# A change to a kernel

A Trainium2 kernel in raw Bass. Each change is traced through the code before it is run; then its result is given, and at the end why.

## The inputs

The reference program's inputs, by name, type and shape:

~~~text
r_dense_features: float32 [512, 128]
ids: int32 [512, 26]
tbl_0: float32 [1250, 128]
tbl_1: float32 [1000, 128]
tbl_2: float32 [1250, 128]
tbl_3: float32 [1250, 128]
tbl_4: float32 [12500, 128]
tbl_5: float32 [1250, 128]
tbl_6: float32 [125000, 128]
tbl_7: float32 [1000, 128]
tbl_8: float32 [12500, 128]
tbl_9: float32 [1250, 128]
tbl_10: float32 [1250, 128]
tbl_11: float32 [1250, 128]
tbl_12: float32 [12500, 128]
tbl_13: float32 [1000, 128]
tbl_14: float32 [12500, 128]
tbl_15: float32 [12500, 128]
tbl_16: float32 [1000, 128]
tbl_17: float32 [12500, 128]
tbl_18: float32 [1250, 128]
tbl_19: float32 [1000, 128]
tbl_20: float32 [1250, 128]
tbl_21: float32 [1000, 128]
tbl_22: float32 [12500, 128]
tbl_23: float32 [1000, 128]
tbl_24: float32 [1250, 128]
tbl_25: float32 [1000, 128]
W_top1: float32 [607, 512]
b_top1: float32 [512]
W_top2: float32 [512, 256]
b_top2: float32 [256]
W_top3: float32 [256, 1]
~~~

## The kernel

This version passes the check below.

~~~python
from contextlib import ExitStack
import numpy as np
import concourse.bass as bass
from concourse import mybir
F32 = mybir.dt.float32
F32R = mybir.dt.float32r
I32 = mybir.dt.int32
ALU = mybir.AluOpType
ACT = mybir.ActivationFunctionType
TABLES = 26
FEATURES = TABLES + 1
SLOTS = 32
COLUMNS = 14
PAIR_PARTS = 4
HOT = (0, 2, 3, 1, 7, 13, 16, 19, 21, 23, 25)
HOT_PARTS = (10, 10, 10, 8, 8, 8, 8, 8, 8, 8, 8)
STEPS = ((0, 8, 2), (0, 0, 8), (1, 8, 2), (1, 0, 8), (2, 8, 2), (2, 0, 8)) + tuple((n, 0, 8) for n in range(3, len(HOT)))
STEP_PARTS = 8
GATHERED = tuple(i for i in range(TABLES) if i not in HOT)
UNIT, BLOCK = 32, 64
TOGETHER = 4
GROUPS = len(GATHERED) // TOGETHER
SINGLE = len(GATHERED) % TOGETHER
UNITS_PER_TILE = 4
PASSES = 1 + UNITS_PER_TILE
GATHERS = PASSES * GROUPS
TURN_EARLY = {5 + p: p for p in range(9)}
EARLY = len(TURN_EARLY)
WARM = (4, 4, 4, 2)
FEATURE_OF = (0, *(1 + i for i in HOT), *(1 + i for i in GATHERED))
def pair_places():
    for k in range(4):
        for g in range(SLOTS):
            for i in range(PAIR_PARTS):
                c = 4 * i + k
                if g >= FEATURES or c >= COLUMNS:
                    yield 32 * k + g, i, None, False
                elif c + 1 <= g <= c + 13:
                    yield 32 * k + g, i, (c, g), False
                elif c + COLUMNS < FEATURES and g != c + COLUMNS:
                    yield 32 * k + g, i, (min(g, c + COLUMNS), max(g, c + COLUMNS)), True
                else:
                    yield 32 * k + g, i, None, False
FREE_ROWS = ((27, 5, 0, 4), (59, 5, 0, 4), (91, 5, 0, 3), (123, 3, 0, 3), (64, 64, 3, 1))
def dense_places():
    return [(p, i) for row, rows, part, parts in FREE_ROWS for p in range(row, row + rows) for i in range(part, part + parts)]
def pieces():
    whole = [(n * BLOCK, BLOCK) for n in range(7)]
    return whole + [(7 * BLOCK, UNIT), (7 * BLOCK + UNIT, UNIT)]
PIECES = pieces()
def pieces_through(sample):
    return sum(first + count <= sample for first, count in PIECES)
def pass_of(u):
    return PASSES * (u // UNITS_PER_TILE) + 1 + u % UNITS_PER_TILE
def dlrm_program(nc, ids, gathered_tables, hot_ids, hot_tables, dense_t, w_pairs, w_again, w2, columns, last_rows, late_rows, y):
    dim, batch = dense_t.shape
    P = 128
    tiles, units, blocks = batch // P, batch // UNIT, batch // BLOCK
    tile_blocks, quads = P // BLOCK, BLOCK // 4
    hidden1, hidden2 = w_pairs.shape[2], w2.shape[1]
    n1, n2 = hidden1 // P, hidden2 // P
    n_hot = len(HOT)
    table_ring, ids_ring, rows_ring = 5, 5, 9
    passes = tiles * PASSES
    n_steps = len(STEPS)
    hot_list = [(n, c) for n, (of, first, count) in enumerate(STEPS) for c in range(count)]
    act_share = [i for i, (n, c) in enumerate(hot_list) if c == 5]
    assert GROUPS == SINGLE == 3 and hidden1 == 512 and 1 + n_hot + len(GATHERED) == FEATURES
    with ExitStack() as ctx:
        def sbuf(name, shape, dt=F32):
            return ctx.enter_context(nc.sbuf_tensor(name, shape, dt))
        def psum(name, shape):
            return ctx.enter_context(nc.psum_tensor(name, shape, F32))
        def sem(name):
            return ctx.enter_context(nc.semaphore(name))
        ids_sb = sbuf("ids_sb", [P, tiles + 1, GATHERS], I32)
        row_at = sbuf("row_at", [P, tiles, GATHERS], I32)
        rows = sbuf("rows", [P, rows_ring, GROUPS, dim])
        dense_sb = sbuf("dense_sb", [P, batch])
        features_t = sbuf("features_t", [P, batch, SLOTS])
        pairs = sbuf("pairs", [P, 2, 2, PAIR_PARTS, P])
        late_sb = sbuf("late_sb", [P, PAIR_PARTS], I32)
        w_pairs_sb = sbuf("w_pairs_sb", [P, PAIR_PARTS, hidden1])
        w_again_sb = sbuf("w_again_sb", [P, PAIR_PARTS, hidden1])
        w2_sb = sbuf("w2_sb", [P, n1, hidden2])
        b1_sb = sbuf("b1_sb", [P, n1])
        last_rows_sb = sbuf("last_rows_sb", [P, 2, hidden2])
        hidden1_t = sbuf("hidden1_t", [P, n1, P])
        biased2 = sbuf("biased2", [P, hidden2])
        weighed2 = sbuf("weighed2", [P, 2, hidden2])
        ones = sbuf("ones", [1, P])
        y_columns = sbuf("y_columns", [P, tiles])
        y_rows = sbuf("y_rows", [tiles, P])
        ident = sbuf("ident", [P, P])
        row_ids = sbuf("row_ids", [P, 2, max(HOT_PARTS)])
        hot_ids_sb = sbuf("hot_ids_sb", [P, ids_ring, batch], I32)
        table_sb = sbuf("table_sb", [P, table_ring, STEP_PARTS * dim])
        table_hi = sbuf("table_hi", [P, 3, STEP_PARTS * dim], F32R)
        table_lo = sbuf("table_lo", [P, 3, STEP_PARTS * dim], F32R)
        distance = sbuf("distance", [P, 2, batch])
        one_hot = sbuf("one_hot", [P, 2, STEP_PARTS, batch], F32R)
        turn_ps = psum("turn_ps", [P, 2, 512])
        gram_ps = psum("gram_ps", [P, 2, quads, 2 * SLOTS])
        layer1_ps = psum("layer1_ps", [P, 512])
        layer2_ps = psum("layer2_ps", [P, 512])
        ids_in, dense_in, rows_found = sem("ids_in"), sem("dense_in"), sem("rows_found")
        hot_ids_in = [sem(f"hot_ids_in{n}") for n in range(n_hot)]
        hot_in = [sem(f"hot_in{n}") for n in range(n_steps)]
        weights_in, pair_weights_in = sem("weights_in"), sem("pair_weights_in")
        w_summed, start_zeroed = sem("w_summed"), sem("start_zeroed")
        ones_made = sem("ones_made")
        ident_zeroed, ident_made, row_ids_made = sem("ident_zeroed"), sem("ident_made"), sem("row_ids_made")
        hi_made, hi_banked, lo_made, distance_made = sem("hi_made"), sem("hi_banked"), sem("lo_made"), sem("distance_made")
        one_hot_dve, one_hot_act = sem("one_hot_dve"), sem("one_hot_act")
        step_used, hot_placed = sem("step_used"), sem("hot_placed")
        dense_joined = [sem(f"dense_joined{t}") for t in range(tiles)]
        rows_in = [sem(f"rows_in{p}") for p in range(passes)]
        first_ids_in = sem("first_ids_in")
        last_rows_in = sem("last_rows_in")
        turned, placed = sem("turned"), sem("placed")
        dense_placed = sem("dense_placed")
        gram_done, pairs_act, pairs_dve, folded = sem("gram_done"), sem("pairs_act"), sem("pairs_dve"), sem("folded")
        layer1_done, layer1_out = sem("layer1_done"), sem("layer1_out")
        layer2_done, layer2_biased = sem("layer2_done"), sem("layer2_biased")
        y_out, y_turned, y_copied, y_stored = sem("y_out"), sem("y_turned"), sem("y_copied"), sem("y_stored")
        n_pair_loads, n_other_loads = 2, 4
        first_gathered = 1 + n_hot
        flat_features = features_t[:, :, :].rearrange("p b s -> p (b s)")
        def samples_of(p):
            t, h = p // PASSES, p % PASSES - 1
            return (t * P, P) if h < 0 else (t * P + h * UNIT, UNIT)
        def pass_columns(p):
            first, size = samples_of(p)
            slots_of = slice(first_gathered, first_gathered + SINGLE) if size == P else slice(first_gathered + SINGLE, FEATURES)
            return features_t[:, first:first + size, slots_of]
        def turned_pass(p):
            first, size = samples_of(p)
            return turn_ps[:, p % 2, 0:P * GROUPS].rearrange("p (b s) -> p b s", b=size)
        last_turned = turn_ps[:, passes % 2, 0:UNIT * TOGETHER].rearrange("p (b s) -> p b s", s=TOGETHER)
        def pair_block(n, j, k):
            count = len(range(k, COLUMNS, 4))
            first, size = PIECES[n]
            b, nq = first % P + j, size // 4
            at = 2 * COLUMNS * (j % 2)
            src = gram_ps[32 * j:32 * j + FEATURES, n % 2, 0:nq, at:at + 2 * COLUMNS].rearrange("p q (h c) -> p q h c", h=2)
            src = src[:, :, :, k:k + 4 * (count - 1) + 1:4].rearrange("p q h i -> p h i q")
            return pairs[32 * k:32 * k + FEATURES, first // P % 2, :, 0:count, b:b + 4 * (nq - 1) + 1:4], src
        def quadrants_of_act(n):
            return (0,) if n == 7 else (0, 1)
        def hot_bank(n):
            return gram_ps[:, (n + n_hot) % 2, 0:quads // 2, :].rearrange("p q c -> p (q c)")
        banks = [layer1_ps[:, :], layer2_ps[:, :], gram_ps[:, 0, quads // 2:, :].rearrange("p q c -> p (q c)")]
        banked = [(n, c, min(count - c, 4)) for n, (of, first, count) in enumerate(STEPS) for c in range(0, count, 4)]
        def banked_before(n):
            return len([at for at in banked if at[0] < n])
        def columns_of(c, count):
            return slice(c * dim, (c + count) * dim)
        def row_id(n, c):
            of, first, count = STEPS[n]
            return row_ids[:, int(HOT_PARTS[of] != STEP_PARTS), first + c:first + c + 1]
        def last_of_table(n):
            return n + 1 == n_steps or STEPS[n + 1][0] != STEPS[n][0]
        def steps_through(table):
            return len([at for at in STEPS if at[0] <= table])
        def one_hot_at(i):
            n, c = hot_list[i]
            return one_hot[:, n % 2, c, :]
        def parts_made(n, of_act):
            return len([i for i, (m, c) in enumerate(hot_list) if m < n and (i in act_share) == of_act])
        layer1_at = [layer1_ps[:, m * P:(m + 1) * P] for m in range(n1)]
        layer2_at = [layer2_ps[:, h * hidden2:(h + 1) * hidden2] for h in range(2)]
        spare = gram_ps[:, 1, quads // 2:quads // 2 + 2, :].rearrange("p q c -> p (q c)")
        last_layer1_at = [layer1_ps[:, 0:P], turn_ps[:, 0, 0:P], turn_ps[:, 1, 0:P], spare]
        y_rows_at = layer1_ps[0:tiles, P:2 * P]
        def table_of(n):
            of, first, count = STEPS[n]
            at = (sum(HOT_PARTS[:of]) + first) * dim
            return hot_tables[:, at:at + count * dim]
        with nc.Block() as block:
            @block.sync
            def _(sp):
                sp.dma_start(ids_sb[:, 0:2, :], ids[:, 0:2, :]).then_inc(first_ids_in, 16)
                for n, (of, first, count) in enumerate(STEPS):
                    if n == 2:
                        sp.wait_ge(hot_in[0], 16)
                    if of != STEPS[n - 1][0] or n == 0:
                        if of >= ids_ring:
                            sp.wait_ge(one_hot_dve, parts_made(steps_through(of - ids_ring), False))
                            sp.wait_ge(one_hot_act, parts_made(steps_through(of - ids_ring), True))
                        sp.dma_start(hot_ids_sb[:, of % ids_ring, :], hot_ids[of:of + 1, :].broadcast_to([P, batch])).then_inc(hot_ids_in[of], 16)
                    if n >= table_ring:
                        sp.wait_ge(lo_made, banked_before(n - table_ring + 1))
                    if n >= 2:
                        sp.dma_start(table_sb[:, n % table_ring, 0:count * dim], table_of(n)).then_inc(hot_in[n], 16)
                    if n == 3:
                        sp.dma_start(ids_sb[:, 2:, :], ids[:, 2:, :]).then_inc(ids_in, 16)
                sp.dma_start(dense_sb[:, :], dense_t).then_inc(dense_in, 16)
                sp.dma_start(w_pairs_sb[:, :, :], w_pairs).then_inc(pair_weights_in, 16)
                sp.dma_start(w_again_sb[:, :, :], w_again).then_inc(pair_weights_in, 16)
                sp.dma_start(w2_sb[:, :, :], w2.rearrange("(c p) n -> p c n", p=P)).then_inc(weights_in, 16)
                sp.dma_start(last_rows_sb[:, :, :], last_rows.broadcast_to([P, 2, hidden2])).then_inc(weights_in, 16)
                sp.dma_start(b1_sb[:, :], columns).then_inc(weights_in, 16)
                sp.dma_start(late_sb[:, :], late_rows).then_inc(weights_in, 16)
                def join_dense(t):
                    at = 0
                    for row, rows, part, parts in FREE_ROWS:
                        sp.dma_start(pairs[row:row + rows, t % 2, 0, part:part + parts, :],
                                     dense_t[at:at + rows * parts, t * P:(t + 1) * P].rearrange("(r i) b -> r i b", i=parts)
                                     ).then_inc(dense_joined[t], 16)
                        at += rows * parts
                sp.wait_ge(start_zeroed, 4)
                join_dense(0)
                join_dense(1)
                for t in range(tiles - 2):
                    sp.wait_ge(layer1_done, (t + 1) * n1)
                    join_dense(t + 2)
                sp.wait_ge(y_copied, 1)
                sp.dma_start(y.rearrange("(t p) o -> t (p o)", p=P), y_rows[:, :]).then_inc(y_stored, 16)
                sp.wait_ge(y_stored, 16)
            @block.gpsimd
            def _(pool):
                nc.gpsimd.memset(ident[:, :], 0.0).then_inc(ident_zeroed, 1)
                for kind, parts in enumerate((STEP_PARTS, max(HOT_PARTS))):
                    nc.gpsimd.iota(row_ids[:, kind, 0:parts], pattern=[[1, parts]], base=0, channel_multiplier=parts,
                                   allow_small_or_imprecise_dtypes=True).then_inc(row_ids_made, 1)
                pool.wait_ge(ident_zeroed, 1)
                nc.gpsimd.affine_select(out=ident[:, :], in_=ident[:, :], compare_op=ALU.not_equal, fill=1.0,
                                        base=0, pattern=[[-1, P]], channel_multiplier=1).then_inc(ident_made, 1)
                for t in range(tiles):
                    pool.wait_ge(rows_found, 1 + min(t, 1))
                    for h in range(PASSES):
                        p = PASSES * t + h
                        if rows_ring <= p < rows_ring + EARLY:
                            pool.wait_ge(step_used, [n for n, early in TURN_EARLY.items() if early == p - rows_ring][0] + 1)
                        elif p >= rows_ring + EARLY:
                            pool.wait_ge(turned, p - rows_ring - EARLY + 1)
                        for m in range(GROUPS):
                            at = h * GROUPS + m
                            pool.indirect_dma_start(rows[:, p % rows_ring, m, :], None, gathered_tables,
                                                    bass.IndirectOffsetOnAxis(ap=row_at[:, t, at:at + 1], axis=0)
                                                    ).then_inc(last_rows_in if t == tiles - 1 and at == GATHERS - 1
                                                               else rows_in[p], 16)
            @block.scalar
            def _(act):
                act.dma_start(table_sb[:, 0, 0:STEPS[0][2] * dim], table_of(0)).then_inc(hot_in[0], 16)
                act.dma_start(table_sb[:, 1, :], table_of(1)).then_inc(hot_in[1], 16)
                def place_pass(p):
                    if p >= EARLY:
                        act.wait_ge(turned, p - EARLY + 1)
                    else:
                        act.wait_ge(step_used, [n for n, early in TURN_EARLY.items() if early == p][0] + 1)
                    act.copy(pass_columns(p), turned_pass(p)).then_inc(placed, 1)
                def place_last_pass():
                    p, most = passes - 1, TOGETHER * (GROUPS - 1)
                    act.wait_ge(turned, p - EARLY + 1)
                    act.copy(pass_columns(p)[:, :, 0:most], turned_pass(p)[:, :, 0:most]).then_inc(placed, 1)
                    act.wait_ge(turned, p - EARLY + 2)
                    act.copy(pass_columns(p)[:, :, most:], last_turned).then_inc(placed, 1)
                def act_part(n):
                    at = [hot_list[i][0] for i in act_share].index(n)
                    return at, act_share[at]
                def distance_part(n):
                    of = STEPS[n][0]
                    at, i = act_part(n)
                    act.wait_ge(hot_ids_in[of], 16)
                    if at >= 2:
                        act.wait_ge(one_hot_act, at - 1)
                    nc.scalar.activation(distance[:, at % 2, :], hot_ids_sb[:, of % ids_ring, :], ACT.Abs, scale=-1.0,
                                         bias=row_id(*hot_list[i])).then_inc(distance_made, 1)
                def one_hot_part(n):
                    at, i = act_part(n)
                    if n >= 2:
                        act.wait_ge(step_used, n - 1)
                    act.wait_ge(distance_made, at + 1)
                    nc.scalar.activation(one_hot_at(i), distance[:, at % 2, :], ACT.Relu, scale=-1.0,
                                         bias=1.0).then_inc(one_hot_act, 1)
                def high_part(n):
                    act.wait_ge(hot_in[n], 16)
                    if n >= 3:
                        act.wait_ge(step_used, n - 2)
                    own = columns_of(0, STEPS[n][2])
                    nc.scalar.activation(table_hi[:, n % 3, own], table_sb[:, n % table_ring, own], ACT.Copy).then_inc(hi_made, 1)
                def bank_high(n):
                    for at, (step, c, count) in enumerate(banked):
                        if step == n:
                            if at >= 3:
                                act.wait_ge(lo_made, at - 2)
                            act.wait_ge(hi_made, n + 1)
                            nc.scalar.activation(banks[at % 3][:, 0:count * dim], table_hi[:, n % 3, columns_of(c, count)].bitcast(F32),
                                                 ACT.Copy).then_inc(hi_banked, 1)
                def copy_whole(n):
                    of = STEPS[n][0]
                    act.wait_ge(step_used, n + 1)
                    for first, end in ((0, BLOCK), (BLOCK, batch)) if of == n_hot - 1 else ((0, batch),):
                        act.copy(features_t[:, first:end, 1 + of], hot_bank(of)[:, first:end]).then_inc(hot_placed, 1)
                high_part(0)
                bank_high(0)
                high_part(1)
                bank_high(1)
                act.wait_ge(row_ids_made, 2)
                distance_part(1)
                one_hot_part(1)
                high_part(2)
                bank_high(2)
                high_part(3)
                bank_high(3)
                for n in range(2, n_steps):
                    if STEPS[n][2] == STEP_PARTS:
                        one_hot_part(n)
                    if last_of_table(n - 1):
                        copy_whole(n - 1)
                    if n + 2 < n_steps:
                        high_part(n + 2)
                    if n + 1 < n_steps and STEPS[n + 1][2] == STEP_PARTS:
                        distance_part(n + 1)
                    if n + 2 < n_steps:
                        bank_high(n + 2)
                    if n - 1 in TURN_EARLY:
                        place_pass(TURN_EARLY[n - 1])
                copy_whole(n_steps - 1)
                place_pass(TURN_EARLY[n_steps - 1])
                place_pass(pass_of(7))
                def pairs_of_act(n, quadrants=(0, 1)):
                    act.wait_ge(gram_done, n + 1)
                    for j in quadrants:
                        for k in range(4):
                            last = act.copy(*pair_block(n, j, k))
                    if j == quadrants_of_act(n)[-1]:
                        last.then_inc(pairs_act, 1)
                def layer1_relu(t, at):
                    if t >= 1:
                        act.wait_ge(layer2_done, t)
                    for m in range(n1):
                        if t < tiles - 1:
                            act.wait_ge(layer1_done, (t + 1) * n1)
                        else:
                            act.wait_ge(layer1_done, t * n1 + m + 1)
                        nc.scalar.activation(hidden1_t[:, m, :], at[m], ACT.Relu, bias=b1_sb[:, m:m + 1]).then_inc(layer1_out, 1)
                act.wait_ge(weights_in, 16 * n_other_loads)
                pairs_of_act(0)
                pairs_of_act(1)
                place_pass(PASSES * 2)
                place_pass(pass_of(8))
                pairs_of_act(2)
                place_pass(pass_of(9))
                layer1_relu(0, layer1_at)
                pairs_of_act(3)
                place_pass(pass_of(10))
                pairs_of_act(4)
                place_pass(pass_of(11))
                layer1_relu(1, layer1_at)
                place_pass(PASSES * 3)
                pairs_of_act(5, (0,))
                place_pass(pass_of(12))
                place_pass(pass_of(13))
                pairs_of_act(5, (1,))
                pairs_of_act(6, (0,))
                place_pass(pass_of(14))
                pairs_of_act(6, (1,))
                pairs_of_act(7, (0,))
                place_last_pass()
                layer1_relu(2, layer1_at)
                pairs_of_act(8)
                layer1_relu(tiles - 1, last_layer1_at)
                act.wait_ge(y_turned, 1)
                act.copy(y_rows[:, :], y_rows_at).then_inc(y_copied, 1)
            @block.vector
            def _(dve):
                nc.vector.memset(features_t[:, 0:batch // 2, FEATURES:SLOTS], 0.0).then_inc(start_zeroed, 1)
                dve.wait_ge(first_ids_in, 16)
                nc.vector.tensor_tensor(row_at[:, 0, :], ids_sb[:, 1, :], ids_sb[:, 0, :], ALU.add).then_inc(rows_found, 1)
                nc.vector.memset(features_t[:, batch // 2:, FEATURES:SLOTS], 0.0).then_inc(start_zeroed, 1)
                dve.wait_ge(row_ids_made, 2)
                def find_other_rows():
                    dve.wait_ge(ids_in, 16)
                    starts = ids_sb[:, 0:1, :].broadcast_to([P, tiles - 1, GATHERS])
                    nc.vector.tensor_tensor(row_at[:, 1:, :], ids_sb[:, 2:, :], starts, ALU.add).then_inc(rows_found, 1)
                def low_pieces(n, pieces):
                    for at in [at for at, (step, c, count) in enumerate(banked) if step == n][pieces]:
                        step, c, count = banked[at]
                        own = columns_of(c, count)
                        dve.wait_ge(hi_banked, at + 1)
                        nc.vector.tensor_tensor(table_lo[:, n % 3, own], table_sb[:, n % table_ring, own],
                                                banks[at % 3][:, 0:count * dim], ALU.subtract).then_inc(lo_made, 1)
                first_piece, second_piece = slice(0, 1), slice(1, None)
                for i, (n, c) in enumerate(hot_list):
                    of = STEPS[n][0]
                    if c == 0:
                        dve.wait_ge(hot_ids_in[of], 16)
                        if n >= 2:
                            dve.wait_ge(step_used, n - 1)
                    if i not in act_share:
                        nc.vector.tensor_scalar(one_hot_at(i), hot_ids_sb[:, of % ids_ring, :], row_id(n, c),
                                                None, ALU.is_equal).then_inc(one_hot_dve, 1)
                    if n == 0 and c == 1:
                        low_pieces(0, first_piece)
                    if n == 1 and c == 2:
                        low_pieces(1, first_piece)
                    if n == 1 and c == 4:
                        low_pieces(1, second_piece)
                    if n == 3 and c == 0:
                        find_other_rows()
                    if n == n_steps - 1 and c in (1, 4):
                        nc.vector.memset(pairs[:, c // 4, :, :, :], 0.0).then_inc(start_zeroed, 1)
                    if n + 1 < n_steps and n > 0:
                        if c == (7 if n == 1 else min(2, STEPS[n][2] - 1)):
                            low_pieces(n + 1, first_piece)
                        if c == (7 if n == 1 else min(6, STEPS[n][2] - 1)):
                            low_pieces(n + 1, second_piece)
                dve.wait_ge(dense_in, 16)
                nc.vector.tensor_copy(features_t[:, :, 0], dense_sb[:, :]).then_inc(dense_placed, 1)
                dve.wait_ge(pair_weights_in, 16 * n_pair_loads)
                for n in range(PAIR_PARTS):
                    nc.vector.tensor_tensor(w_pairs_sb[:, n, :], w_pairs_sb[:, n, :], w_again_sb[:, n, :], ALU.add).then_inc(w_summed, 1)
                def pairs_of_dve(n):
                    dve.wait_ge(gram_done, n + 1)
                    for j in [j for j in range(4) if j not in quadrants_of_act(n)]:
                        for k in range(4):
                            last = nc.vector.tensor_copy(*pair_block(n, j, k))
                    last.then_inc(pairs_dve, 1)
                def fold(n):
                    dve.wait_ge(pairs_act, n + 1)
                    dve.wait_ge(pairs_dve, n + 1)
                    first, size = PIECES[n]
                    dve.wait_ge(dense_joined[first // P], 16 * len(FREE_ROWS))
                    b = first % P
                    both = pairs[:, first // P % 2, :, :, b:b + size]
                    late = late_sb[:, :].rearrange("p (i o) -> p i o", o=1).broadcast_to([P, PAIR_PARTS, size])
                    nc.vector.copy_predicated(both[:, 0], late, both[:, 1]).then_inc(folded, 1)
                def score(t):
                    dve.wait_ge(layer2_done, t + 1)
                    biased = layer2_at[t % 2]
                    if t < tiles - 1:
                        nc.vector.tensor_tensor(biased2[:, :], layer2_at[t % 2], last_rows_sb[:, 0, :], ALU.add).then_inc(layer2_biased, 1)
                        dve.wait_ge(layer2_biased, t + 1)
                        biased = biased2[:, :]
                    nc.vector.scalar_tensor_tensor(weighed2[:, t % 2, :], biased, 0.0, last_rows_sb[:, 1, :], ALU.max, ALU.mult,
                                                   accum_out=y_columns[:, t:t + 1]).then_inc(y_out, 1)
                nc.vector.memset(ones[:, :], 1.0).then_inc(ones_made, 1)
                dve.wait_ge(weights_in, 16 * n_other_loads)
                pairs_of_dve(0)
                pairs_of_dve(1)
                fold(0)
                fold(1)
                pairs_of_dve(2)
                fold(2)
                pairs_of_dve(3)
                fold(3)
                score(0)
                pairs_of_dve(4)
                fold(4)
                pairs_of_dve(5)
                fold(5)
                score(1)
                pairs_of_dve(6)
                pairs_of_dve(7)
                fold(6)
                fold(7)
                pairs_of_dve(8)
                fold(8)
                score(2)
                score(3)
            @block.tensor
            def _(pe):
                def turn_pass(p):
                    if p >= 2:
                        pe.wait_ge(placed, p - 1)
                    pe.wait_ge(rows_in[p], 16 * GROUPS)
                    wide = P // samples_of(p)[1]
                    for m in range(GROUPS):
                        out = turned_pass(p)[:, :, m * wide:(m + 1) * wide].rearrange("p b s -> p s b")
                        last = nc.tensor.transpose(out, rows[:, p % rows_ring, m, :], ident[:, :])
                    if p >= EARLY:
                        last.then_inc(turned, 1)
                def turn_last_pass():
                    p = passes - 1
                    pe.wait_ge(placed, p - 1)
                    pe.wait_ge(rows_in[p], 16 * (GROUPS - 1))
                    for m in range(GROUPS - 1):
                        out = turned_pass(p)[:, :, m * TOGETHER:(m + 1) * TOGETHER].rearrange("p b s -> p s b")
                        last = nc.tensor.transpose(out, rows[:, p % rows_ring, m, :], ident[:, :])
                    last.then_inc(turned, 1)
                    pe.wait_ge(placed, p)
                    pe.wait_ge(last_rows_in, 16)
                    nc.tensor.transpose(last_turned.rearrange("p b s -> p s b"), rows[:, p % rows_ring, GROUPS - 1, :], ident[:, :]).then_inc(turned, 1)
                def products(n):
                    first, size = PIECES[n]
                    if n < 2:
                        pe.wait_ge(dense_placed, 1)
                        pe.wait_ge(hot_placed, n_hot + n)
                    pe.wait_ge(placed, pass_of((first + size) // UNIT - 1) + 1 + (first + size == batch))
                    if n >= 2:
                        pe.wait_ge(pairs_act, n - 1)
                        pe.wait_ge(pairs_dve, n - 1)
                    for q in range(size // 4):
                        for h in range(2):
                            b = first + q * 4 + 2 * h
                            last = nc.tensor.matmul(gram_ps[64 * h:64 * h + SLOTS + FEATURES, n % 2, q, 0:4 * COLUMNS],
                                                    flat_features[:, b * SLOTS:b * SLOTS + SLOTS + FEATURES],
                                                    features_t[:, b:b + 2, 0:2 * COLUMNS], start=True, stop=True)
                    last.then_inc(gram_done, 1)
                def layer1_pairs(t, m, at):
                    pe.wait_ge(folded, pieces_through((t + 1) * P))
                    for i in range(PAIR_PARTS):
                        last = nc.tensor.matmul(at[m], w_pairs_sb[:, i, m * P:(m + 1) * P], pairs[:, t % 2, 0, i, :],
                                                start=(i == 0), stop=(i == PAIR_PARTS - 1))
                    last.then_inc(layer1_done, 1)
                def layer1(t, parts):
                    if t >= 1:
                        pe.wait_ge(layer1_out, t * n1)
                    for m in parts:
                        layer1_pairs(t, m, layer1_at)
                def layer2(t):
                    if t >= 1:
                        pe.wait_ge(layer2_biased, t)
                    for i in range(n1):
                        if t == tiles - 1:
                            pe.wait_ge(layer1_out, t * n1 + i + 1)
                        elif i == 0:
                            pe.wait_ge(layer1_out, (t + 1) * n1)
                        last = nc.tensor.matmul(layer2_at[t % 2], hidden1_t[:, i, :], w2_sb[:, i, :],
                                                start=(i == 0 and t < tiles - 1), stop=(i == n1 - 1))
                    last.then_inc(layer2_done, 1)
                def last_bias():
                    pe.wait_ge(layer2_biased, tiles - 1)
                    pe.wait_ge(weights_in, 16 * n_other_loads)
                    pe.wait_ge(ones_made, 1)
                    nc.tensor.matmul(layer2_at[(tiles - 1) % 2], ones[:, :], last_rows_sb[0:1, 0, :], start=True, stop=False)
                pe.wait_ge(ident_made, 1)
                for copies in WARM:
                    idents = ident[:, :].rearrange("p (o c) -> p o c", o=1).broadcast_to([P, copies, P])
                    nc.tensor.matmul(turn_ps[:, 1, 0:copies * P], ident[:, :], idents, start=True, stop=True)
                for i, (n, c) in enumerate(hot_list):
                    of, first, count = STEPS[n]
                    if c == STEP_PARTS - 2 and n in TURN_EARLY:
                        turn_pass(TURN_EARLY[n])
                    if c == 0 and of >= 2:
                        pe.wait_ge(hot_placed, of - 1)
                    if c == 0:
                        pe.wait_ge(hi_made, n + 1)
                    if c % 4 == 0:
                        pe.wait_ge(lo_made, banked.index((n, c, min(count - c, 4))) + 1)
                    if i in act_share:
                        pe.wait_ge(one_hot_act, act_share.index(i) + 1)
                    else:
                        pe.wait_ge(one_hot_dve, i + 1 - len([a for a in act_share if a < i]))
                    own = columns_of(c, 1)
                    begins, ends = n == 0 or of != STEPS[n - 1][0], last_of_table(n)
                    nc.tensor.matmul(hot_bank(of), table_hi[:, n % 3, own], one_hot_at(i),
                                     start=(begins and c == 0), stop=False)
                    last = nc.tensor.matmul(hot_bank(of), table_lo[:, n % 3, own], one_hot_at(i),
                                            start=False, stop=(ends and c == count - 1))
                    if c == count - 1:
                        last.then_inc(step_used, 1)
                turn_pass(pass_of(7))
                products(0)
                products(1)
                turn_pass(PASSES * 2)
                turn_pass(pass_of(8))
                products(2)
                turn_pass(pass_of(9))
                pe.wait_ge(w_summed, PAIR_PARTS)
                layer1(0, (0, 1, 2, 3))
                products(3)
                turn_pass(pass_of(10))
                layer2(0)
                products(4)
                layer1(1, (0, 1))
                turn_pass(pass_of(11))
                layer1(1, (2, 3))
                turn_pass(PASSES * 3)
                products(5)
                turn_pass(pass_of(12))
                layer2(1)
                turn_pass(pass_of(13))
                products(6)
                turn_pass(pass_of(14))
                layer1(2, (0,))
                products(7)
                layer1(2, (1, 2))
                turn_last_pass()
                layer1(2, (3,))
                products(8)
                layer2(2)
                for m in range(n1):
                    layer1_pairs(tiles - 1, m, last_layer1_at)
                last_bias()
                layer2(tiles - 1)
                pe.wait_ge(y_out, tiles)
                nc.tensor.transpose(y_rows_at, y_columns[:, :], ident[:, :]).then_inc(y_turned, 1)
def kernel(**inputs):
    import numpy as _np
    import concourse.bacc as _bacc
    from concourse import mybir as _mybir
    from concourse.bass_utils import run_bass_kernel_spmd as _run
    nc = _bacc.Bacc("TRN2", target_bir_lowering=False, num_devices=1)
    arrays = {}
    def give(name, a):
        a = _np.ascontiguousarray(a)
        arrays[f"in_{name}"] = a
        return nc.dram_tensor(f"in_{name}", a.shape, _mybir.dt.from_np(a.dtype), kind="ExternalInput").ap()
    w1 = _np.asarray(inputs["W_top1"])
    dim = inputs["r_dense_features"].shape[1]
    pair_row = {}
    for a in range(FEATURES):
        for b in range(a + 1, FEATURES):
            pair_row[a, b] = dim + len(pair_row)
    w_pairs = _np.zeros((128, PAIR_PARTS, w1.shape[1]), w1.dtype)
    late_rows = _np.zeros((128, PAIR_PARTS), _np.int32)
    for p, i, pair, late in pair_places():
        late_rows[p, i] = late
        if pair is not None:
            w_pairs[p, i] = w1[pair_row[tuple(sorted(FEATURE_OF[s] for s in pair))]]
    w_again = _np.zeros_like(w_pairs)
    for d, (p, i) in enumerate(dense_places()):
        w_pairs[p, i] = w1[d]
        w_again[p, i] = w1[dim + len(pair_row) + d]
    columns = _np.asarray(inputs["b_top1"]).reshape(-1, 128).T
    last_rows = _np.stack([_np.asarray(inputs[n]).reshape(-1) for n in ("b_top2", "W_top3")])[None]
    tables = [_np.asarray(inputs[f"tbl_{i}"]) for i in range(TABLES)]
    ids = _np.asarray(inputs["ids"])
    single = ids[:, list(GATHERED[:SINGLE])].reshape(-1, 128, SINGLE).transpose(1, 0, 2)
    by_unit = ids[:, list(GATHERED[SINGLE:])].reshape(-1, UNITS_PER_TILE, UNIT, GROUPS, TOGETHER)
    by_unit = by_unit.transpose(4, 2, 0, 1, 3).reshape(128, -1, UNITS_PER_TILE * GROUPS)
    starts = _np.cumsum([0] + [tables[i].shape[0] for i in GATHERED])[:-1].astype(_np.int32)
    single_starts = _np.tile(starts[None, :SINGLE], (128, 1))
    unit_starts = _np.tile(_np.repeat(starts[SINGLE:].reshape(GROUPS, TOGETHER).T, UNIT, axis=0), UNITS_PER_TILE)
    table_starts = _np.concatenate([single_starts, unit_starts], axis=1).astype(_np.int32)
    hot_tables = []
    for i, parts in zip(HOT, HOT_PARTS):
        padded = _np.zeros((128 * parts, dim), w1.dtype)
        padded[:tables[i].shape[0]] = tables[i]
        hot_tables.append(padded.reshape(128, parts * dim))
    args = [
        give("ids", _np.concatenate([table_starts[:, None], _np.concatenate([single, by_unit], axis=2)], axis=1)),
        give("gathered_tables", _np.concatenate([tables[i] for i in GATHERED])),
        give("hot_ids", ids.T[list(HOT)]),
        give("hot_tables", _np.concatenate(hot_tables, axis=1)),
        give("dense_t", _np.asarray(inputs["r_dense_features"]).T),
        give("w_pairs", w_pairs),
        give("w_again", w_again),
        give("w2", inputs["W_top2"]),
        give("columns", columns),
        give("last_rows", last_rows),
        give("late_rows", late_rows),
    ]
    y = nc.dram_tensor("y", (inputs["ids"].shape[0], 1), _mybir.dt.float32, kind="ExternalOutput").ap()
    dlrm_program(nc, *args, y)
    r = _run(nc, [arrays], core_ids=[0])
    return r.results[0]["y"]
~~~

## The check

Each version is built for the chip and then run in the instruction-level simulator with its race detector on. The run must end, and the outputs must be finite and agree with the reference within bounds. A version can fail by a data race, a semaphore race, a deadlock, NaN or inf, wrong values, a read of memory that it has not written, or a refusal by the build. The simulator fills memory that was never written with NaN and refuses most reads of bytes that still belong to an earlier tile.

## Change 1, to the kernel above

~~~diff
--- before.py
+++ after.py
@@ -12,9 +12,9 @@
 SLOTS = 32
 COLUMNS = 14
 PAIR_PARTS = 4
-HOT = (0, 2, 3, 1, 7, 13, 16, 19, 21, 23, 25)
-HOT_PARTS = (10, 10, 10, 8, 8, 8, 8, 8, 8, 8, 8)
-STEPS = ((0, 8, 2), (0, 0, 8), (1, 8, 2), (1, 0, 8), (2, 8, 2), (2, 0, 8)) + tuple((n, 0, 8) for n in range(3, len(HOT)))
+HOT = (0, 2, 3, 5, 9, 1, 7, 13, 16, 19, 21, 23, 25)
+HOT_PARTS = (10, 10, 10, 10, 10, 8, 8, 8, 8, 8, 8, 8, 8)
+STEPS = tuple(step for n, parts in enumerate(HOT_PARTS) for step in ((n, 8, 2), (n, 0, 8)) if parts == 10 or step[1] == 0)
 STEP_PARTS = 8
 GATHERED = tuple(i for i in range(TABLES) if i not in HOT)
 UNIT, BLOCK = 32, 64
@@ -23,8 +23,8 @@
 SINGLE = len(GATHERED) % TOGETHER
 UNITS_PER_TILE = 4
 PASSES = 1 + UNITS_PER_TILE
-GATHERS = PASSES * GROUPS
-TURN_EARLY = {5 + p: p for p in range(9)}
+GATHERS = SINGLE + UNITS_PER_TILE * GROUPS
+TURN_EARLY = {5 + p: p for p in range(13)}
 EARLY = len(TURN_EARLY)
 WARM = (4, 4, 4, 2)
 FEATURE_OF = (0, *(1 + i for i in HOT), *(1 + i for i in GATHERED))
@@ -65,7 +65,7 @@
     n_steps = len(STEPS)
     hot_list = [(n, c) for n, (of, first, count) in enumerate(STEPS) for c in range(count)]
     act_share = [i for i, (n, c) in enumerate(hot_list) if c == 5]
-    assert GROUPS == SINGLE == 3 and hidden1 == 512 and 1 + n_hot + len(GATHERED) == FEATURES
+    assert GROUPS == 3 and SINGLE > 0 and hidden1 == 512 and 1 + n_hot + len(GATHERED) == FEATURES
     with ExitStack() as ctx:
         def sbuf(name, shape, dt=F32):
             return ctx.enter_context(nc.sbuf_tensor(name, shape, dt))
@@ -133,9 +133,11 @@
             first, size = samples_of(p)
             slots_of = slice(first_gathered, first_gathered + SINGLE) if size == P else slice(first_gathered + SINGLE, FEATURES)
             return features_t[:, first:first + size, slots_of]
+        def gathers_of(p):
+            return SINGLE if samples_of(p)[1] == P else GROUPS
         def turned_pass(p):
             first, size = samples_of(p)
-            return turn_ps[:, p % 2, 0:P * GROUPS].rearrange("p (b s) -> p b s", b=size)
+            return turn_ps[:, p % 2, 0:P * gathers_of(p)].rearrange("p (b s) -> p b s", b=size)
         last_turned = turn_ps[:, passes % 2, 0:UNIT * TOGETHER].rearrange("p (b s) -> p b s", s=TOGETHER)
         def pair_block(n, j, k):
             count = len(range(k, COLUMNS, 4))
@@ -234,8 +236,8 @@
                             pool.wait_ge(step_used, [n for n, early in TURN_EARLY.items() if early == p - rows_ring][0] + 1)
                         elif p >= rows_ring + EARLY:
                             pool.wait_ge(turned, p - rows_ring - EARLY + 1)
-                        for m in range(GROUPS):
-                            at = h * GROUPS + m
+                        for m in range(gathers_of(p)):
+                            at = m if h == 0 else SINGLE + (h - 1) * GROUPS + m
                             pool.indirect_dma_start(rows[:, p % rows_ring, m, :], None, gathered_tables,
                                                     bass.IndirectOffsetOnAxis(ap=row_at[:, t, at:at + 1], axis=0)
                                                     ).then_inc(last_rows_in if t == tiles - 1 and at == GATHERS - 1
@@ -319,7 +321,6 @@
                         place_pass(TURN_EARLY[n - 1])
                 copy_whole(n_steps - 1)
                 place_pass(TURN_EARLY[n_steps - 1])
-                place_pass(pass_of(7))
                 def pairs_of_act(n, quadrants=(0, 1)):
                     act.wait_ge(gram_done, n + 1)
                     for j in quadrants:
@@ -339,10 +340,7 @@
                 act.wait_ge(weights_in, 16 * n_other_loads)
                 pairs_of_act(0)
                 pairs_of_act(1)
-                place_pass(PASSES * 2)
-                place_pass(pass_of(8))
                 pairs_of_act(2)
-                place_pass(pass_of(9))
                 layer1_relu(0, layer1_at)
                 pairs_of_act(3)
                 place_pass(pass_of(10))
@@ -465,9 +463,9 @@
                 def turn_pass(p):
                     if p >= 2:
                         pe.wait_ge(placed, p - 1)
-                    pe.wait_ge(rows_in[p], 16 * GROUPS)
+                    pe.wait_ge(rows_in[p], 16 * gathers_of(p))
                     wide = P // samples_of(p)[1]
-                    for m in range(GROUPS):
+                    for m in range(gathers_of(p)):
                         out = turned_pass(p)[:, :, m * wide:(m + 1) * wide].rearrange("p b s -> p s b")
                         last = nc.tensor.transpose(out, rows[:, p % rows_ring, m, :], ident[:, :])
                     if p >= EARLY:
@@ -552,13 +550,9 @@
                                             start=False, stop=(ends and c == count - 1))
                     if c == count - 1:
                         last.then_inc(step_used, 1)
-                turn_pass(pass_of(7))
                 products(0)
                 products(1)
-                turn_pass(PASSES * 2)
-                turn_pass(pass_of(8))
                 products(2)
-                turn_pass(pass_of(9))
                 pe.wait_ge(w_summed, PAIR_PARTS)
                 layer1(0, (0, 1, 2, 3))
                 products(3)
~~~

### Trace

1. The diff, hunk by hunk.
 - HOT, HOT_PARTS: 13 hot tables, five of them with 10 parts. STEPS is now generated.
 - GATHERS = SINGLE + 4*GROUPS. TURN_EARLY maps steps 5..17 to passes 0..12.
 - The assert is loosened to `GROUPS == 3 and SINGLE > 0`.
 - `gathers_of(p)` is new, and `turned_pass` uses it to size its view of turn_ps.
 - Pool: gather count and index `at` into row_at; buffer rows; semaphores rows_in and last_rows_in.
 - ACT: the place_pass calls for passes 9, 10, 11 and 12 are removed.
 - PE `turn_pass`: rows_in threshold and loop count.
 - PE tail: the turn_pass calls for 9, 10, 11 and 12 are removed.

2. Constants. GATHERED has 26-13 = 13 entries, so GROUPS = 3, SINGLE = 1 and GATHERS = 1+12 = 13. STEPS are 0 (0,8,2), 1 (0,0,8), 2 (1,8,2), 3 (1,0,8), 4 (2,8,2), 5 (2,0,8), 6 (3,8,2), 7 (3,0,8), 8 (4,8,2), 9 (4,0,8), then 10..17 with count 8. That makes n_steps = 18. The first six match the old tuple, so the constants tied to n = 0, 1 and 3 still meet the same shapes. tiles = 4 follows from nine pieces covering 512 samples; passes = 20.

3. Host layout. Does a row of 13 ids match `at`? single gives [128,4,1]. by_unit reshapes 12 columns to (4,4,32,3,4) and ends as [128,4,12]. single_starts is one column and unit_starts twelve. On the device h = 0 gives at = 0, h = 1 gives 1..3, and h = 4 gives 10..12. The last is GATHERS-1 = 12 at t = 3, so last_rows_in still gets the final gather. This closes. Whether tables 5 and 9 have at most 1280 rows is left open here.

4. Shapes of a single pass. Pass 0: `turned_pass` is 128 columns viewed [P,128,1]; pass_columns takes slot 14:15, also [P,128,1]; wide = 1, so the transpose output is [P,1,128]. A unit pass has 384 columns as b = 32, s = 12, and slots 15..26 are 12 wide. Both fit the 512-column bank. Closed.

5. PSUM parity. `hot_bank(n)` uses (n + n_hot) % 2, and 13 has the parity of 11, so the last table (12) sits in gram index 1. products(0) waits hot_placed 13 and writes index 0; products(1) waits 14, and the copies total 12 + 2 = 14. Closed by `pe.wait_ge(hot_placed, n_hot + n)`.

6. Counts of turned and placed. EARLY = 13, so turned counts from pass 13: passes 13..18 give 6, and the last pass gives 7 and 8. `place_last_pass` waits 19-13+1 = 7, then 8. On ACT, passes 0..11 are placed at the ends of iterations n = 6..17, and pass 12 by `place_pass(TURN_EARLY[n_steps - 1])`. Then come 13, 14 and so on, so the removed calls are covered on ACT. placed ends at 21, which is the wait of products(8): 19+1+1. No deadlock shows here.

7. Does PE issue every early pass? The line is
 `if c == STEP_PARTS - 2 and n in TURN_EARLY: turn_pass(TURN_EARLY[n])`.
 It needs c == 6. Step 5 (count 8) reaches c = 6 and issues pass 0. Step 6 is (3,8,2): c takes only 0 and 1, so pass 1 is never issued. Step 7 issues pass 2. Step 8 is (4,8,2): pass 3 is never issued. Step 9 issues pass 4, a middle step 13 issues pass 8, and step 17 issues pass 12. In the old tuple every step from 5 on had count 8. No later line issues passes 1 or 3.

8. Does that hang? `place_pass(1)` waits only `step_used` 7, which the final matmul of step 6 raises regardless; pass 3 waits step_used 9. The placed counter therefore goes on. turn_pass(2) waits placed 1, turn_pass(4) placed 3, turn_pass(5) placed 4. All are met. No hang.

9. What does ACT copy for passes 1 and 3? turn_ps index 1 was last written by the warm-up: `nc.tensor.matmul(turn_ps[:, 1, 0:copies * P], ident[:, :], idents, ...)`, with up to 512 columns. The 384 columns read are copies of the identity: written, finite, and ordered before ACT by the PE-raised step_used. So neither NaN nor an unwritten read. Features 15..26 of samples 0..31 (pass 1) and 64..95 (pass 3) get identity entries in place of embeddings. Wrong values are certain if the run reaches the comparison.

10. For passes 1 and 3 turn_pass holds the only wait on rows_in[p]: `pe.wait_ge(rows_in[p], 16 * gathers_of(p))`. So nothing waits on rows_in[1] or rows_in[3]. Pool reuses the ring: pass 10 writes rows slot 10 % 9 = 1, m = 0, after step_used for early == 1, which is step 6, value 7. Pass 1 wrote slot 1, m = 0..2. Does step_used 7 imply that pass 1's gathers landed? By that point PE has waited for rows_in[0] only, so no chain leads from pass 1's completion to pass 10's issue.

11. Could the shared issuing queue order the two writes? Both are indirect DMAs from the Pool queue. The Trainium skill's page DMA: Bandwidth & Descriptors states that two DMAs through the same engine and queue are not ordered, and that the completion semaphore is the ordering available. So the gather of pass 1 into rows[:,1,0,:] and that of pass 10 into the same bytes are two unordered writes. Pass 12 repeats this in slot 3 against pass 3, with all three m: its wait is step_used 9, after PE waited for rows_in[0] and rows_in[2] only.

12. Are the other reuses of the ring ordered? Pass 9 over slot 0 waits step_used 6, raised after PE waited rows_in[0] and transposed pass 0 in step 5. Pass 11 over slot 2 waits value 8, after step 7. Pass 19 over slot 1 waits for early pass 10, step 15, value 16. Those close.

13. Remaining places. The hot_ids ring waits use `steps_through(of - ids_ring)`, computed from STEPS. The act_share and banked lists are computed too, and `distance_part` is guarded by count 8. ids_sb and row_at shrink and the big buffers keep their sizes. The added semaphores (4 hot_in, 2 hot_ids_in) leave the total under the 256 on the core, of which some are reserved.

14. Weighing. One cause, the c == 6 test that two-part steps never meet, gives two faults. The overwrite of rows slots 1 and 3 without a completion wait is met during the run, at the gathers of passes 10 and 12, and a race detector needs no bad timing to see it. The wrong features show only in the final comparison, and would be the result if the detector took one queue's DMAs as ordered. The forecast is a data race first, with wrong values as the close alternative.

Verdict before the run: it fails with a data race (chance of passing: 3 in 100).

### Result

The version failed with a data race.

~~~text
RaceCondition: Single-core race (core 0)
WRITE(rows) without proper synchronization with prior op WRITE(rows) that updates rows_in1 to 16, but this WRITE only waited on rows_in1 >= 0. Both are SDMA packets (numbered per (queue, engine) ring, over the whole run, in the order their producers registered them): prior is packets on SWDGE queue 0 (qPoolDynamic) engines 0,1,2,3,4,5,6,7,8,9,10,11,12,13,14,15 (#1 on engine 0); current is packets on SWDGE queue 0 (qPoolDynamic) engines 0,1,2,3,4,5,6,7,8,9,10,11,12,13,14,15 (#26 on engine 0): same ring (engine 0), but no packet from #1 up to (not including) #26 carries DMB or WB, and a bit on t [cut]
Prior Instruction I-161 :  PL DMACopy out=[dt.float32@rows_set+384:[[3456, 128], [1, 128]]] in=[dt.float32@in_gathered_tables_set:[[128, 218750], [1, 128]], dt.int32@row_at_set+1:[[52, 128], [1, 1]], R[Pool_last_index_159]] queue=qPoolDynamic mode=Copy oob_is_err=True cce_op=AluOpType.bypass single_packet=False ant_dge_precooked=False  update:S[rows_in1]+=16
Current Instruction I-240 :  PL DMACopy out=[dt.float32@rows_set+384:[[3456, 128], [1, 128]]] in=[dt.float32@in_gathered_tables_set:[[128, 218750], [1, 128]], dt.int32@row_at_set+26:[[52, 128], [1, 1]], R[Pool_last_index_238]] queue=qPoolDynamic mode=Copy oob_is_err=True cce_op=AluOpType.bypass single_packet=False ant_dge_precooked=False  update:S[rows_in10]+=16
~~~

## Trying a fix

Step 10 found this, from step 7's skipped turn: I-161 is pass 1's first gather (`rows_in1`), I-240 pass 10's (`rows_in10`), both at `rows_set+384`. The wait is `rows_in1 >= 0`. Two-part steps 6 and 8 need a turn of their own; that also mends pass 3.

~~~diff
--- before.py
+++ after.py
@@ -531,5 +531,5 @@
                 for i, (n, c) in enumerate(hot_list):
                     of, first, count = STEPS[n]
-                    if c == STEP_PARTS - 2 and n in TURN_EARLY:
+                    if c == min(STEP_PARTS - 2, count - 1) and n in TURN_EARLY:
                         turn_pass(TURN_EARLY[n])
                     if c == 0 and of >= 2:
~~~

Passes 1 and 3 now turn at c = 1 of steps 6 and 8, before the matmul that raises `step_used` to 7 and 9, so the gathers and copies that wait on it are ordered. The new risk is a deadlock: pass 3 waits for `placed` 2, which needs only `step_used` 7 and low parts made earlier. Tables 5 and 9 exceeding 1280 rows remains a smaller risk. Chance of passing: 90 in 100.

The patched version passed the check.

The pass confirms that waiting for and turning passes 1 and 3 removes the race; it was not run on a chip. The patch cures the fault and gives up no part of the change. A Pool wait on `rows_in` would leave the features wrong. The forecast's "needs only" is false: `high_part(9)` also waits for `hot_in[9]`. The 1280-row risk was already gone: the first run had passed `padded[:tables[i].shape[0]] = tables[i]`.

## Why change 1 failed

A ring slot filled by DMA may be refilled only once the engine that issues the refill knows the earlier DMA complete; here nothing that Pool had waited for showed that. The Trainium skill's DMA page says two DMAs through one queue are not ordered. Before the change every step from 5 on had eight parts, so each early pass met its wait on `rows_in[p]` in `turn_pass` before the `step_used` that Pool relies on. On the chip too nothing orders the two writes, so the older gather could land last; and by the code passes 1 and 3 would copy warm-up identity data (not run).

The trace in hindsight. Step 7 decided it, and steps 10 and 11 followed it to the unordered gathers that the run reported. The result settles step 11's question: the message notes the same ring and no DMB or WB packet between the writes. Step 3 left open whether tables 5 and 9 fit in 1280 rows; they do, since the failing version already got past the host's padding and reached the simulator. The second fault, of step 9, wrong features for samples 0..31 and 64..95, was not reached; the patched version lacks it, since each pass is now transposed.

To carry over. When a schedule tuple is regenerated with shorter steps, check every action keyed to a fixed inner index (here c == 6) for steps that never reach it, and list the semaphore waits lost with each skipped action, especially those that protect ring slots filled by DMA.
